# A change to a kernel

A Trainium2 kernel in raw Bass. Each change is traced through the code before it is run; then its result is given, and at the end why.

## The inputs

The reference program's inputs, by name, type and shape:

~~~text
x: float32 [16, 100, 512]
ctx_1024: float32 [16, 722, 512]
mask_BxSxS2_ff0: float32 [16, 100, 722]
g_xattn: float32 [1]
g_ffn: float32 [1]
L0_xattn_Wq: float32 [512, 512]
L0_xattn_bq: float32 [512]
L0_xattn_Wk: float32 [512, 512]
L0_xattn_bk: float32 [512]
L0_xattn_Wv: float32 [512, 512]
L0_xattn_bv: float32 [512]
L0_xattn_Wo: float32 [512, 512]
L0_xattn_bo: float32 [512]
L0_ffn_w1: float32 [8, 512, 1024]
L0_ffn_b1: float32 [8, 1024]
L0_ffn_w2: float32 [8, 1024, 1024]
L0_ffn_b2: float32 [8, 1024]
L0_ffn_w3: float32 [8, 1024, 512]
L0_ffn_b3: float32 [8, 512]
L0_ffn_gate_w: float32 [512, 8]
L0_ffn_gate_b: float32 [8]
~~~

## The kernel

This version passes the check below. Parts that the changes do not touch are left out, as marked.

~~~python
from contextlib import ExitStack
import numpy as np
import concourse.bass as bass
from concourse import mybir
F32 = mybir.dt.float32
F32R = mybir.dt.float32r
I32 = mybir.dt.int32
U32 = mybir.dt.uint32
ALU = mybir.AluOpType
ACT = mybir.ActivationFunctionType
AX = mybir.AxisListType
P = 128
B, S, D = 16, 100, 512
T = 722
H, HD = 16, 32
DT = D // P
# ... lines 17 to 19 left out
TT = 121
TP = NT * TT
HALF = T // 2
EVEN = HALF + HALF % 2
HALVES = [(0, EVEN), (EVEN, EVEN)]
SCALE = float(HD) ** -0.5
EPS = 1e-5
# ... lines 27 to 45 stand in the diff
EARLIER, IN_ALL = 64, 128
def build(nc, x, ctx_in, mask, g_x, g_f, wq, bq, wk, bk, wv, bv, wo, bo,
          w1, b1, w2, b2, w3, b3, gw, gb, out):
    xs_dram = nc.dram_tensor("expert_in_rows", [ROWS, ROW], F32, kind="Internal").ap()
    top = ExitStack()
    with top:
        def sb(stack, name, shape, dt=F32):
            return stack.enter_context(nc.sbuf_tensor(name, shape, dt))
        def sem(name):
            return top.enter_context(nc.semaphore(name))
        bank_rows = top.enter_context(nc.psum_tensor("bank_rows", [P, 8, 512], F32))
# ... lines 57 to 74 stand in the diff
    bk_loaded = sem("bk_loaded")
    small_loaded = sem("small_loaded")
# ... lines 77 to 81 left out
    ident_step = sem("ident_step")
    pads_zero = sem("pads_zero")
# ... lines 84 to 89 stand in the diff
    xln_loaded = sem("xln_loaded")
    xres_loaded = sem("xres_loaded")
# ... lines 92 to 126 left out
    y_ready = sem("y_ready")
# ... lines 128 to 140 left out
    mem = ExitStack()
    with mem:
        wq_sb = sb(mem, "wq_sb", [P, DT, D])
        wo_sb = sb(mem, "wo_sb", [P, DT, D])
        wk_hl = [sb(mem, f"wk_{n}", [P, DT, D], F32R) for n in ("high", "low")]
        wv_hl = [sb(mem, f"wv_{n}", [P, DT, D], F32R) for n in ("high", "low")]
# ... lines 147 to 157 left out
        ctx_t = [sb(mem, f"ctx_t_{n}", [P, DT, TP], F32R) for n in ("high", "low")]
        k_t = sb(mem, "k_t", [P, DT, 2, 2 * EVEN], F32R)
        v_sb = sb(mem, "v_sb", [TT, NT, H, 2, HD], F32R)
        q_pad = [sb(mem, f"q_pad_{n}", [P, DT, HQ, S], F32R) for n in ("high", "low")]
# ... lines 162 to 181 left out
        before = sb(mem, "before", [S, S])
# ... lines 183 to 185 left out
        next_row = sb(mem, "next_row", [P, E])
# ... lines 187 to 196 left out
        either = sb(mem, "either", [S, E])
        row_of = sb(mem, "row_of", [S, E])
# ... lines 199 to 216 stand in the diff
            pads = (ctx_sb[96:TT, NT - 1, :], eps[:], q_pad[0][:].bitcast(F32), q_pad[1][:].bitcast(F32),
                    probs[:, :, T:TP])
            for k, (pad, value) in enumerate(zip(pads, (0.0, EPS, 0.0, 0.0, 0.0))):
                nc.gpsimd.memset(pad, value).then_inc(pads_zero, 1)
                pool.wait_ge(pads_zero, k + 1)
            nc.gpsimd.memset(ident[:], 0.0).then_inc(ident_step, 1)
            pool.wait_ge(ident_step, 1)
            nc.gpsimd.affine_select(out=ident[:], in_=ident[:], compare_op=ALU.not_equal, fill=1.0,
                                    base=0, pattern=[[-1, P]], channel_multiplier=1).then_inc(ident_step, 1)
            nc.gpsimd.memset(filling[:], 0.0).then_inc(fill_step, 1)
            pool.wait_ge(fill_step, 1)
            for t in range(TPB):
                nc.gpsimd.iota(filling[:, t, D:D + 1].bitcast(I32), [[0, 1]], base=B * S + t * P,
                               channel_multiplier=1).then_inc(fill_step, 1)
                pool.wait_ge(fill_step, t + 2)
# ... lines 232 to 240 stand in the diff
            for dst, value in ((before, 0.0), (ones, 1.0), (up_to, 1.0)):
                nc.gpsimd.memset(dst[:], value).then_inc(route_consts, 1)
                made += 1
                pool.wait_ge(route_consts, made)
            nc.gpsimd.affine_select(out=before[:], in_=before[:], compare_op=ALU.is_ge, fill=1.0,
                                    base=0, pattern=[[-1, S]], channel_multiplier=1).then_inc(route_consts, 1)
            made += 1
            pool.wait_ge(route_consts, made)
# ... lines 249 to 254 stand in the diff
                pool.sem_inc(scatter_go, 1)
                for k in range(2):
                    nc.gpsimd.indirect_dma_start(
                        out=xs_dram, out_offset=bass.IndirectOffsetOnAxis(ap=pair_row[:, k:k + 1], axis=0),
                        in_=x2[:, k, :], in_offset=None).then_inc(rows_scattered, 16)
            with pool.Fori(0, B) as b:
                scatter(b)
            pool.wait_ge(rows_scattered, 32 * B)
        @block.sync
        def _(sp):
            def load_ctx(n):
                src = batch_rows(ctx_in, n)
                for i in range(NT):
                    rows = min(TT, T - i * TT)
                    sp.dma_start(ctx_sb[0:rows, i, :], src[i * TT:i * TT + rows, :]).then_inc(ctx_loaded, 16)
# ... lines 270 to 630 left out
        def _(dve):
# ... lines 632 to 775 left out
            def make_table():
                done = [0]
                def then(ins):
                    done[0] += 1
                    ins.then_inc(table_step, 1)
# ... lines 781 to 801 stand in the diff
                    for i in range(0 if b is None else 4, NT):
# ... lines 803 to 848 left out
            dve.wait_ge(route_consts, ROUTE_CONSTS)
# ... lines 850 to 855 left out
CHUNKS_OF = (DT, HT, HT // 2)
EARLY = 5
AHEAD = [(0, k, 0) for k in range(CHUNKS_OF[0])] + [(1, k, 0) for k in range(EARLY)]
# ... lines 859 to 874 stand in the diff
    xs_transposed = sem("xs_transposed")
    xs_hi = sem("xs_hi")
    xs_lo = sem("xs_lo")
    h1_ready = sem("h1_ready")
# ... lines 879 to 881 left out
    h2_ready = sem("h2_ready")
# ... lines 883 to 903 stand in the diff
        xs_sb = sb(mem, "xs_sb", [P, TPB, ROW])
        next_number = sb(mem, "next_number", [P, TPB], U32)
        next_weight = sb(mem, "next_weight", [P, TPB])
# ... lines 907 to 917 stand in the diff
        def before_in_stage(i, ahead):
            if ahead:
                return AHEAD[i - STAGES] if i >= STAGES else None
            if i >= STAGES:
                return IN_BLOCK[i - STAGES]
            which, k, of_next = IN_BLOCK[i - STAGES]
            return which, k, of_next - 1
# ... lines 925 to 939 stand in the diff
                last = before_in_stage(i, ahead)
                if last is not None:
                    sp.wait_ge(chunk_lo[last[0]], CHUNKS_OF[last[0]] * (n + last[2]) + last[1] + 1)
                rows, _, kt = chunk_source(which, k)
                src = as_rows((w1, w2, w3)[which][bass.ds(e, 1), rows, :]).rearrange("(t p) n -> p t n", p=P)
# ... lines 945 to 969 stand in the diff
                if has_next:
                    e_next, row_next = expert(n + 1), first_row_of(n + 1)
                for i, (_, _, of_next) in enumerate(IN_BLOCK):
# ... lines 973 to 995 stand in the diff
                pool.sem_inc(pool_go, 1)
            def read_carried(n):
# ... lines 998 to 1000 left out
                nc.gpsimd.tensor_copy(next_number[:], xs_sb[:, :, D].bitcast(U32)).then_inc(carried_loaded, 1)
# ... lines 1002 to 1036 stand in the diff
        def _(pe):
            def transpose_rows(n):
                pe.wait_ge(xs_loaded, 16 * n + 16)
                for t in range(TPB):
                    if not (isinstance(n, int) and n == 0):
                        pe.wait_ge(xs_lo, TPB * (n - 1) + t + 1)
                    for c in range(DT):
                        last = nc.tensor.transpose(xt_bank[t][:, c * P:(c + 1) * P],
                                                   xs_sb[:, t, c * P:(c + 1) * P], ident[:])
                    last.then_inc(xs_transposed, 1)
            def hidden(n, layer):
                src, kt = hidden_input(layer)
                w = w_hl[layer]
                ready, g_done, hi_done, lo_done = layer_sems[layer]
# ... lines 1051 to 1054 left out
                for m, k in tiles:
                    if k == 0 and m >= 4:
                        pe.wait_ge(g_done, HT * n + m - 3)
                    elif k == 0 and layer == 1:
                        pe.wait_ge(h1_gelu, HT * n + m + 5)
                    if m == 0:
                        pe.wait_ge(chunk_lo[layer], CHUNKS_OF[layer] * n + k + 1)
                        if layer == 1:
                            pe.wait_ge(h1_lo, HT * n + k + 1)
                    for s, (a, c) in enumerate(PRODUCTS):
                        last = nc.tensor.matmul(mm_bank[m % 4][:, 0:BLOCK], w[a][:, k, m * P:(m + 1) * P],
                                                src[c][:, k, :], start=(k == 0 and s == 0),
                                                stop=(k == kt - 1 and s == 2))
                    if k == kt - 1:
                        last.then_inc(ready, 1)
# ... lines 1070 to 1076 stand in the diff
                            pe.wait_ge(h2_lo, HT * n + k + 1)
                        for s, (a, c) in enumerate(PRODUCTS):
                            last = nc.tensor.matmul(y_bank[t][:], h_hl[1][a][:, k, t * P:(t + 1) * P],
# ... lines 1080 to 1094 stand in the diff
            src = stage[:, place_in_ring(i, ahead)[0], :].rearrange("p (t n) -> p t n", t=kt)
            return src, w_hl[which][0][:, tiles, :], w_hl[which][1][:, tiles, :]
        def numbers(part):
            return [IN_BLOCK.index(c) for c in part]
        @block.scalar
        def _(act):
# ... lines 1101 to 1107 stand in the diff
                nc.scalar.activation(hi, src, ACT.Copy).then_inc(chunk_hi[which], 1)
            def rows_high(n):
                for t in range(TPB):
                    act.wait_ge(xs_transposed, TPB * n + t + 1)
                    src = xt_bank[t][:].rearrange("p (c s) -> p c s", c=DT)
                    nc.scalar.activation(xs_t[0][:, :, t * P:(t + 1) * P], src, ACT.Copy).then_inc(xs_hi, 1)
            def bias_of(n, layer, m):
                if isinstance(n, int):
                    return biases[:, n % 2, layer, m:m + 1]
                return biases[:, bass.ds(n % 2, 1), layer, m:m + 1].rearrange("p a b -> p (a b)")
            def gelu_tile(n, layer, m):
                ready, g_done, hi_done, lo_done = layer_sems[layer]
                act.wait_ge(ready, HT * n + m + 1)
                if m >= 2:
                    act.wait_ge(lo_done, HT * n + m - 1)
                elif layer == 1:
                    act.wait_ge(h1_lo, HT * n + HT - 1 + m)
                elif m == 0:
                    act.wait_ge(h2_lo, HT * n)
                nc.scalar.activation(gelu[:, m % 2, :], mm_bank[m % 4][:, 0:BLOCK], ACT.Gelu,
                                     bias=bias_of(n, layer, m)).then_inc(g_done, 1)
            def body(n, has_next):
                act.wait_ge(bias_loaded, 32 * n + 32)
                second_rest = numbers(SECOND_REST)
                for m in range(HT):
                    gelu_tile(n, 0, m)
                    if m % 2 and m // 2 < len(second_rest):
                        chunk_high(n, second_rest[m // 2])
                for m, i in enumerate(numbers(THIRD_AND_NEXT)):
                    gelu_tile(n, 1, m)
                    if m % 2 == 0 or has_next:
                        chunk_high(n, i)
                if has_next:
# ... lines 1141 to 1154 stand in the diff
                which, k, of_next = (AHEAD if ahead else IN_BLOCK)[i]
                dve.wait_ge(chunk_hi[which], CHUNKS_OF[which] * (n + of_next) + k + 1)
                src, hi, lo = chunk_places(i, ahead)
                nc.vector.tensor_tensor(lo, src, hi.bitcast(F32), ALU.subtract).then_inc(chunk_lo[which], 1)
            def rows_low(n):
                for t in range(TPB):
                    dve.wait_ge(xs_hi, TPB * n + t + 1)
                    src = xt_bank[t][:].rearrange("p (c s) -> p c s", c=DT)
                    at = slice(t * P, (t + 1) * P)
                    nc.vector.tensor_tensor(xs_t[1][:, :, at], src, xs_t[0][:, :, at].bitcast(F32),
                                            ALU.subtract).then_inc(xs_lo, 1)
            def split_tile(n, layer, m):
                ready, g_done, hi_done, lo_done = layer_sems[layer]
                hi, lo = (h_hl[layer][a][:, m, :] for a in (0, 1))
                dve.wait_ge(g_done, HT * n + m + 1)
                nc.vector.tensor_copy(hi, gelu[:, m % 2, :]).then_inc(hi_done, 1)
# ... lines 1171 to 1181 stand in the diff
                for m in range(HT):
                    split_tile(n, 0, m)
                    if m % 2 and m // 2 < len(second_rest):
                        chunk_low(n, second_rest[m // 2])
                for m, i in enumerate(numbers(THIRD_AND_NEXT)):
                    split_tile(n, 1, m)
                    if m % 2 == 0 or has_next:
                        chunk_low(n, i)
                if has_next:
                    rows_low(n + 1)
# ... lines 1192 to 1204 stand in the diff
        "L0_ffn_w3", "L0_ffn_b3", "L0_ffn_gate_w", "L0_ffn_gate_b"]
# ... lines 1206 to 1223 left out
~~~

## The check

Each version is built for the chip and then run in the instruction-level simulator with its race detector on. The run must end, and the outputs must be finite and agree with the reference within bounds. A version can fail by a data race, a semaphore race, a deadlock, NaN or inf, wrong values, a read of memory that it has not written, or a refusal by the build. The simulator fills memory that was never written with NaN and refuses most reads of bytes that still belong to an earlier tile.

## Change 1, to the kernel above

~~~diff
--- before.py
+++ after.py
@@ -27,19 +27,22 @@
 E, HID = 8, 1024
 HT = HID // P
 BLOCK = 256
-NBLOCKS = (2 * B * S + E * (BLOCK - 1)) // BLOCK
-REGION = B * S + BLOCK
+UNITS = (2 * B * S + E * (P - 1)) // P
+NSMALL = E
+NBIG = (UNITS - NSMALL) // 2
+REGION = -(-B * S // P) * P
 SPARE_ROW = E * REGION
 ROWS = SPARE_ROW + BLOCK
 ROW = D + 2
-MAXB = -(-B * S // BLOCK)
+MAXB = -(-B * S // P)
+MAXPAIRS = MAXB // 2
 TPB = BLOCK // P
 BIG = float(np.finfo(np.float32).max)
 PRODUCTS = ((0, 0), (0, 1), (1, 0))
 SCORE_BUFS = 3
 LN_STEPS = 6
 PADS = 5
-ROUTE_CONSTS = 12
+ROUTE_CONSTS = 14
 STEP_EITHER = 11
 ROUTE_STEPS = STEP_EITHER + 10
 HELD_AFTER = (5, 6)
@@ -57,18 +60,17 @@
         banks = [bank_rows[:, i, :] for i in range(8)]
         ident = sb(top, "ident", [P, P])
         filling = sb(top, "filling", [P, TPB, ROW])
-        expert_end = sb(top, "expert_end", [1, E], I32)
-        block_expert = sb(top, "block_expert", [1, NBLOCKS], I32)
-        block_row = sb(top, "block_row", [1, NBLOCKS], I32)
-        attention(nc, sb, sem, bank_rows, banks, ident, filling, expert_end, block_expert, block_row,
+        block_expert = sb(top, "block_expert", [1, NSMALL + NBIG], I32)
+        block_row = sb(top, "block_row", [1, NSMALL + NBIG], I32)
+        attention(nc, sb, sem, bank_rows, banks, ident, filling, block_expert, block_row,
                   xs_dram, x, ctx_in, mask, g_x, g_f, wq, bq, wk, bk, wv, bv, wo, bo, gw, gb, out)
-        experts(nc, sb, sem, banks, ident, filling, expert_end, block_expert, block_row,
+        experts(nc, sb, sem, banks, ident, filling, block_expert, block_row,
                 xs_dram, w1, b1, w2, b2, w3, b3, out)
 def batch_rows(a, n):
     return a[n] if isinstance(n, int) else a[bass.ds(n, 1), :, :].rearrange("a s d -> (a s) d")
 def out_rows(out, n):
     return out[n * S:(n + 1) * S, :] if isinstance(n, int) else out[bass.ds(n * S, S), :]
-def attention(nc, sb, sem, bank_rows, banks, ident, filling, expert_end, block_expert, block_row,
+def attention(nc, sb, sem, bank_rows, banks, ident, filling, block_expert, block_row,
               xs_dram, x, ctx_in, mask, g_x, g_f, wq, bq, wk, bk, wv, bv, wo, bo, gw, gb, out):
     score_bank, pt_bank, o_bank = banks[0:4], banks[4:6], banks[6:8]
     score_pair = [bank_rows[0:S, 2 * k:2 * k + 2, :] for k in range(2)]
@@ -84,6 +86,7 @@
     gates_ready = sem("gates_ready")
     fill_step = sem("fill_step")
     spare_filled = sem("spare_filled")
+    regions_filled = sem("regions_filled")
     route_consts = sem("route_consts")
     ctx_loaded = sem("ctx_loaded")
     mask_loaded = sem("mask_loaded")
@@ -199,18 +202,25 @@
         row_pick = sb(mem, "row_pick", [S, 2, E])
         row_f = sb(mem, "row_f", [S, 2])
         pair_row = sb(mem, "pair_row", [S, 2], U32)
-        block_rows_below = sb(mem, "block_rows_below", [1, E, MAXB])
-        block_id = sb(mem, "block_id", [1, NBLOCKS, E])
-        block_start = sb(mem, "block_start", [1, NBLOCKS])
+        rows_below = sb(mem, "rows_below", [1, E, MAXB])
+        pair_below = sb(mem, "pair_below", [1, E, MAXPAIRS])
+        big_id = sb(mem, "big_id", [1, NBIG, E])
+        big_start = sb(mem, "big_start", [1, NBIG])
+        small_id = sb(mem, "small_id", [1, NSMALL])
         pairs_of = sb(mem, "pairs_of", [1, E])
         over = sb(mem, "over", [1, E, MAXB])
-        blocks_of = sb(mem, "blocks_of", [1, E])
-        blocks_end = sb(mem, "blocks_end", [1, E])
+        over_pair = sb(mem, "over_pair", [1, E, MAXPAIRS])
+        units_of = sb(mem, "units_of", [1, E])
+        blocks_of = sb(mem, "blocks_of", [1, 2, E])
+        blocks_end = sb(mem, "blocks_end", [1, 2, E])
         up_to = sb(mem, "up_to", [1, E, E])
-        blocks_to = sb(mem, "blocks_to", [1, E, E])
+        blocks_to = sb(mem, "blocks_to", [1, 2, E, E])
         shift = sb(mem, "shift", [1, E])
-        ended = sb(mem, "ended", [1, 2, NBLOCKS, E])
-        table_f = sb(mem, "table_f", [1, 3, NBLOCKS])
+        ended = sb(mem, "ended", [1, 2, NBIG, E])
+        table_f = sb(mem, "table_f", [1, 3, NBIG])
+        small_f = sb(mem, "small_f", [1, 7, NSMALL])
+        small_ended = sb(mem, "small_ended", [1, 4, NSMALL, E])
+        pair_step = sb(mem, "pair_step", [1, E - 1])
         block = mem.enter_context(nc.Block())
         @block.gpsimd
         def _(pool):
@@ -232,9 +242,11 @@
             made = 0
             for dst, pattern, step in ((expert_id, [[1, E]], 0), (first_row, [[REGION, E]], 0),
                                        (next_row, [[REGION, E]], 0), (token, [[0, 1]], 1),
-                                       (block_rows_below, [[0, E], [BLOCK, MAXB]], 0),
-                                       (block_id, [[1, NBLOCKS], [0, E]], 0), (block_start, [[BLOCK, NBLOCKS]], 0)):
-                nc.gpsimd.iota(dst[:], pattern, base=0, channel_multiplier=step,
+                                       (rows_below, [[0, E], [P, MAXB]], 0),
+                                       (pair_below, [[0, E], [BLOCK, MAXPAIRS]], 0),
+                                       (big_id, [[1, NBIG], [0, E]], 0), (big_start, [[BLOCK, NBIG]], 0),
+                                       (small_id, [[1, NSMALL]], 0)):
+                nc.gpsimd.iota(dst[:], pattern, base=P if dst is pair_below else 0, channel_multiplier=step,
                                allow_small_or_imprecise_dtypes=True).then_inc(route_consts, 1)
                 made += 1
                 pool.wait_ge(route_consts, made)
@@ -249,6 +261,10 @@
             nc.gpsimd.affine_select(out=up_to[:], in_=up_to[:], compare_op=ALU.is_ge, fill=0.0,
                                     base=0, pattern=[[1, E], [-1, E]], channel_multiplier=0).then_inc(route_consts, 1)
             assert made + 1 == ROUTE_CONSTS
+            for e in range(E):
+                pool.dma_start(xs_dram[e * REGION:(e + 1) * REGION, :].rearrange("(t p) d -> p t d", p=P),
+                               filling[:, 0:1, :].broadcast_to([P, REGION // P, ROW])).then_inc(regions_filled, 16)
+            pool.wait_ge(regions_filled, 16 * E)
             def scatter(b):
                 pool.wait_ge(route_step, ROUTE_STEPS * b + ROUTE_STEPS)
                 pool.wait_ge(x2_copied, b + 1)
@@ -781,21 +797,51 @@
                     dve.wait_ge(table_step, done[0])
                 def across(ap, n):
                     return ap.rearrange("p (o a) -> p o a", o=1).broadcast_to([ap.shape[0], n, ap.shape[1]])
-                then(nc.vector.tensor_copy(expert_end[:], next_row[0:1, :]))
+                def down(ap, n):
+                    return ap.rearrange("p (a o) -> p a o", o=1).broadcast_to([1, ap.shape[1], n])
                 then(nc.vector.tensor_tensor(pairs_of[:], next_row[0:1, :], first_row[0:1, :], ALU.subtract))
-                then(nc.vector.tensor_tensor(over[:], pairs_of[:].rearrange("p (e o) -> p e o", o=1).broadcast_to([1, E, MAXB]),
-                                             block_rows_below[:], ALU.is_gt))
-                then(nc.vector.reduce_sum(blocks_of[:], over[:], AX.X))
-                then(nc.vector.tensor_tensor(blocks_to[:], across(blocks_of[:], E), up_to[:], ALU.mult))
+                then(nc.vector.tensor_tensor(over[:], down(pairs_of[:], MAXB), rows_below[:], ALU.is_gt))
+                then(nc.vector.tensor_tensor(over_pair[:], down(pairs_of[:], MAXPAIRS), pair_below[:], ALU.is_gt))
+                then(nc.vector.reduce_sum(units_of[:], over[:], AX.X))
+                then(nc.vector.reduce_sum(blocks_of[:, 0], over_pair[:], AX.X))
+                then(nc.vector.scalar_tensor_tensor(blocks_of[:, 1], blocks_of[:, 0], -2.0, units_of[:],
+                                                    ALU.mult, ALU.add))
+                for a in range(2):
+                    then(nc.vector.tensor_tensor(blocks_to[:, a], across(blocks_of[:, a], E), up_to[:], ALU.mult))
                 then(nc.vector.reduce_sum(blocks_end[:], blocks_to[:], AX.X))
-                then(nc.vector.tensor_tensor(ended[:, 0], across(blocks_end[:], NBLOCKS), block_id[:], ALU.is_le))
+                after, is_after, half_unit, expert_s, expert_p, row_s, row_p = (small_f[:, k, :] for k in range(7))
+                then(nc.vector.tensor_scalar(after, small_id[:], blocks_end[:, 1, E - 1:E], None, ALU.subtract))
+                then(nc.vector.tensor_scalar(is_after, after, 0.0, None, ALU.is_ge))
+                then(nc.vector.tensor_scalar(half_unit, after, float(2 * NBIG), 0.5, ALU.add, ALU.mult))
+                then(nc.vector.tensor_tensor(small_ended[:, 0], across(blocks_end[:, 1], NSMALL),
+                                             down(small_id[:], E), ALU.is_le))
+                then(nc.vector.tensor_tensor(small_ended[:, 1], across(blocks_end[:, 0], NSMALL),
+                                             down(half_unit, E), ALU.is_le))
+                then(nc.vector.tensor_scalar(shift[:], blocks_of[:, 0], -float(BLOCK), float(REGION), ALU.mult, ALU.add))
+                then(nc.vector.tensor_tensor(pair_step[:], blocks_of[:, 0, 1:E], blocks_of[:, 0, 0:E - 1], ALU.subtract))
+                then(nc.vector.tensor_scalar(pair_step[:], pair_step[:], float(BLOCK), float(REGION), ALU.mult, ALU.add))
+                then(nc.vector.tensor_tensor(small_ended[:, 2, :, 0:E - 1], small_ended[:, 0, :, 0:E - 1],
+                                             across(pair_step[:], NSMALL), ALU.mult))
+                then(nc.vector.tensor_scalar(small_ended[:, 2, :, E - 1:E], small_ended[:, 0, :, E - 1:E],
+                                             float(REGION), None, ALU.mult))
+                then(nc.vector.tensor_tensor(small_ended[:, 3], small_ended[:, 1], across(shift[:], NSMALL), ALU.mult))
+                then(nc.vector.reduce_sum(small_f[:, 3:7, :], small_ended[:], AX.X))
+                then(nc.vector.scalar_tensor_tensor(row_p, half_unit, float(BLOCK), row_p, ALU.mult, ALU.add))
+                then(nc.vector.scalar_tensor_tensor(row_s, blocks_of[:, 0, 0:1].broadcast_to([1, NSMALL]),
+                                                    float(BLOCK), row_s, ALU.mult, ALU.add))
+                for of_odd, of_pair in ((expert_s, expert_p), (row_s, row_p)):
+                    then(nc.vector.tensor_tensor(of_pair, of_pair, of_odd, ALU.subtract))
+                    then(nc.vector.tensor_tensor(of_pair, of_pair, is_after, ALU.mult))
+                    then(nc.vector.tensor_tensor(of_odd, of_odd, of_pair, ALU.add))
+                then(nc.vector.tensor_scalar(block_expert[:, 0:NSMALL], expert_s, float(E - 1), None, ALU.min))
+                then(nc.vector.tensor_scalar(block_row[:, 0:NSMALL], row_s, float(SPARE_ROW), None, ALU.min))
+                then(nc.vector.tensor_tensor(ended[:, 0], across(blocks_end[:, 0], NBIG), big_id[:], ALU.is_le))
                 then(nc.vector.reduce_sum(table_f[:, 0, :], ended[:, 0], AX.X))
-                then(nc.vector.tensor_scalar(block_expert[:], table_f[:, 0, :], float(E - 1), None, ALU.min))
-                then(nc.vector.tensor_scalar(shift[:], blocks_of[:], -float(BLOCK), float(REGION), ALU.mult, ALU.add))
-                then(nc.vector.tensor_tensor(ended[:, 1], ended[:, 0], across(shift[:], NBLOCKS), ALU.mult))
+                then(nc.vector.tensor_scalar(block_expert[:, NSMALL:], table_f[:, 0, :], float(E - 1), None, ALU.min))
+                then(nc.vector.tensor_tensor(ended[:, 1], ended[:, 0], across(shift[:], NBIG), ALU.mult))
                 then(nc.vector.reduce_sum(table_f[:, 1, :], ended[:, 1], AX.X))
-                then(nc.vector.tensor_tensor(table_f[:, 2, :], table_f[:, 1, :], block_start[:], ALU.add))
-                then(nc.vector.tensor_scalar(block_row[:], table_f[:, 2, :], float(SPARE_ROW), None, ALU.min))
+                then(nc.vector.tensor_tensor(table_f[:, 2, :], table_f[:, 1, :], big_start[:], ALU.add))
+                then(nc.vector.tensor_scalar(block_row[:, NSMALL:], table_f[:, 2, :], float(SPARE_ROW), None, ALU.min))
             def between(b, n):
                 if n is not None:
                     dve.wait_ge(xln_loaded, 16 * n + 16)
@@ -859,16 +905,16 @@
 SECOND_REST = [(1, k, 0) for k in range(EARLY, CHUNKS_OF[1])]
 THIRD_AND_NEXT = [c for k in range(CHUNKS_OF[2]) for c in ((2, k, 0), (0, k, 1))]
 NEXT_SECOND = [(1, k, 1) for k in range(EARLY)]
-ROWS_AT_START = (2, 3)
 IN_BLOCK = SECOND_REST + THIRD_AND_NEXT + NEXT_SECOND
 STAGES = 4
 ROWS_BEFORE = len(SECOND_REST) + 6
-def experts(nc, sb, sem, banks, ident, filling, expert_end, block_expert, block_row,
+def experts(nc, sb, sem, banks, ident, filling, block_expert, block_row,
             xs_dram, w1, b1, w2, b2, w3, b3, out):
     mm_bank, y_bank, xt_bank = banks[0:4], banks[4:6], banks[6:8]
     chunk_loaded = [sem(f"chunk_loaded_{i}") for i in range(STAGES)]
     chunk_hi = [sem(f"w{i}_hi") for i in (1, 2, 3)]
     chunk_lo = [sem(f"w{i}_lo") for i in (1, 2, 3)]
+    plain_loaded = [[sem(f"plain_w{i}_loaded_{k}") for k in range(2)] for i in (1, 2, 3)]
     bias_loaded = sem("bias_loaded")
     b3_loaded = sem("b3_loaded")
     xs_loaded = sem("xs_loaded")
@@ -883,21 +929,41 @@
     h2_gelu = sem("h2_gelu")
     h2_hi = sem("h2_hi")
     h2_lo = sem("h2_lo")
+    small_xs_loaded = [sem(f"small_xs_loaded_{k}") for k in range(2)]
+    small_bias_loaded = [sem(f"small_bias_loaded_{k}") for k in range(2)]
+    small_transposed = sem("small_transposed")
+    small_xt = sem("small_xt")
+    small_hidden = sem("small_hidden")
+    small_gelu = sem("small_gelu")
     y_ready = sem("ye_ready")
     carried_loaded = sem("carried_loaded")
     carried_step = sem("carried_step")
+    small_carried = sem("small_carried")
     y_biased = sem("y_biased")
     y_weighed = sem("y_weighed")
     pool_go = sem("pool_go")
     small_go = sem("small_go")
-    first_tail_filled = sem("first_tail_filled")
-    tails_filled = sem("tails_filled")
     rows_added = sem("rows_added")
     layer_sems = ((h1_ready, h1_gelu, h1_hi, h1_lo), (h2_ready, h2_gelu, h2_hi, h2_lo))
     mem = ExitStack()
     with mem:
-        w_hl = [[sb(mem, f"w{i}_{n}", [P, kt, cols], F32R) for n in ("high", "low")]
-                for i, (kt, cols) in enumerate(((DT, HID), (HT, HID), (HT, D)), start=1)]
+        start = -(-nc.sbuf_base // 32) * 32
+        shapes = ((DT, HID), (HT, HID), (HT, D))
+        at = [start]
+        for kt, cols in shapes:
+            at += [at[-1] + kt * cols * 4, at[-1] + 2 * kt * cols * 4]
+        h_at = at[-1]
+        sb(mem, "arena", [P, (h_at + 4 * HT * BLOCK * 4 - start) // 4 + 8])
+        def placed(name, shape, dt, offset):
+            return nc.alloc_sbuf_tensor_at(name, shape, dt, offset=offset)
+        w_hl = [[placed(f"w{i + 1}_{n}", [P, *shapes[i]], F32R, at[2 * i + a]) for a, n in enumerate(("high", "low"))]
+                for i in range(3)]
+        plain = [[placed(f"plain_w{i + 1}_{a}", [P, *shapes[i]], F32, at[2 * i + a]) for a in range(2)]
+                 for i in range(3)]
+        h_hl = [[placed(f"h{i + 1}_{n}", [P, HT, BLOCK], F32R, h_at + (2 * i + a) * HT * BLOCK * 4)
+                 for a, n in enumerate(("high", "low"))] for i in range(2)]
+        small_h = [placed(f"small_h{i + 1}", [P, HT, P], F32, h_at + i * HT * P * 4) for i in range(2)]
+        small_x = placed("small_x", [P, 2, DT, P], F32, h_at + HT * BLOCK * 4)
         stage = sb(mem, "stage", [P, STAGES, HID])
         biases = sb(mem, "biases", [P, 2, 2, HT])
         b3_sb = sb(mem, "b3_sb", [P, D])
@@ -907,11 +973,11 @@
         number = sb(mem, "number", [P, TPB], U32)
         weight = sb(mem, "weight", [P, TPB])
         xs_t = [sb(mem, f"xs_t_{n}", [P, DT, BLOCK], F32R) for n in ("high", "low")]
-        h_hl = [[sb(mem, f"h{i}_{n}", [P, HT, BLOCK], F32R) for n in ("high", "low")] for i in (1, 2)]
         gelu = sb(mem, "gelu", [P, 2, BLOCK])
         y_biased_sb = sb(mem, "y_biased_sb", [P, TPB, D])
         y_sb = sb(mem, "y_sb", [P, TPB, D])
         block = mem.enter_context(nc.Block())
+        SMALL_HIDDEN = 2 * HT
         def place_in_ring(i, ahead):
             at = i if ahead else len(AHEAD) + i
             return at % STAGES, at // STAGES
@@ -925,15 +991,13 @@
         def chunk_source(which, k):
             kt = 1 if which < 2 else 2
             return slice(k * kt * P, (k + 1) * kt * P), slice(k * kt, (k + 1) * kt), kt
-        def tail_rows(end):
-            return xs_dram[bass.ds(end, BLOCK), :].rearrange("(t p) d -> p t d", p=P)
         def as_rows(ap):
             return ap.rearrange("a k n -> (a k) n")
         @block.sync
         def _(sp):
             def expert(n):
-                return sp.value_load(block_expert[0:1, n:n + 1] if isinstance(n, int)
-                                     else block_expert[0:1, bass.ds(n, 1)], min_val=0, max_val=E - 1)
+                at = slice(NSMALL + n, NSMALL + n + 1) if isinstance(n, int) else bass.ds(n + NSMALL, 1)
+                return sp.value_load(block_expert[0:1, at], min_val=0, max_val=E - 1)
             def load_chunk(n, e, i, ahead=False):
                 which, k, of_next = (AHEAD if ahead else IN_BLOCK)[i]
                 stage_no, _ = place_in_ring(i, ahead)
@@ -945,25 +1009,30 @@
                 dst = stage[:, stage_no, :].rearrange("p (t n) -> p t n", t=kt)
                 sp.dma_start(dst, src).then_inc(chunk_loaded[stage_no], 16)
             def first_row_of(n):
-                return sp.value_load(block_row[0:1, n:n + 1] if isinstance(n, int)
-                                     else block_row[0:1, bass.ds(n, 1)], min_val=0, max_val=SPARE_ROW)
-            def load_small(n, e, row):
+                at = slice(NSMALL + n, NSMALL + n + 1) if isinstance(n, int) else bass.ds(n + NSMALL, 1)
+                return sp.value_load(block_row[0:1, at], min_val=0, max_val=SPARE_ROW)
+            def load_biases(n, e, loaded):
+                for i, vec in enumerate((b1, b2)):
+                    sp.dma_start(biases_of(n)[:, i, :],
+                                 vec[bass.ds(e, 1), :, :].rearrange("a p t -> (a p) t")).then_inc(loaded, 16)
+            def load_rows(n, e, row):
                 if not (isinstance(n, int) and n == 0):
                     sp.wait_ge(h1_gelu, HT * (n - 1) + 1)
                     sp.sem_inc(small_go, 1)
                     sp.wait_ge(xs_transposed, TPB * n)
                     sp.wait_ge(carried_loaded, 2 * n)
-                    sp.wait_ge(tails_filled, 16 * E)
+                else:
+                    sp.wait_ge(small_transposed, NSMALL)
+                    sp.wait_ge(small_carried, 2 * NSMALL)
                 src = xs_dram[bass.ds(row, BLOCK), :].rearrange("(t p) d -> p t d", p=P)
                 sp.dma_start(xs_sb[:], src).then_inc(xs_loaded, 16)
-                for i, vec in enumerate((b1, b2)):
-                    sp.dma_start(biases_of(n)[:, i, :],
-                                 vec[bass.ds(e, 1), :, :].rearrange("a p t -> (a p) t")).then_inc(bias_loaded, 16)
+                if isinstance(n, int) and n == 0:
+                    sp.wait_ge(small_gelu, SMALL_HIDDEN * (NSMALL - 1))
+                load_biases(n, e, bias_loaded)
             def biases_of(n):
                 return biases[:, n % 2] if isinstance(n, int) else biases[:, bass.ds(n % 2, 1)].rearrange("p a i t -> p (a i) t")
             def load_b3(n, e):
-                if not (isinstance(n, int) and n == 0):
-                    sp.wait_ge(y_biased, TPB * n)
+                sp.wait_ge(y_biased, NSMALL + TPB * n)
                 sp.dma_start(b3_sb[:], b3[bass.ds(e, 1), :].broadcast_to([P, D])).then_inc(b3_loaded, 16)
             def loads(n, has_next):
                 e_now = expert(n)
@@ -973,23 +1042,60 @@
                     if i == len(SECOND_REST):
                         load_b3(n, e_now)
                     if i == ROWS_BEFORE and has_next:
-                        load_small(n + 1, e_next, row_next)
+                        load_rows(n + 1, e_next, row_next)
                     if not of_next:
                         load_chunk(n, e_now, i)
                     elif has_next:
                         load_chunk(n, e_next, i)
-            e = expert(0)
-            row = first_row_of(0)
-            end = sp.value_load(expert_end[0:1, bass.ds(e, 1)], min_val=0, max_val=SPARE_ROW)
-            sp.dma_start(tail_rows(end), filling[:]).then_inc(first_tail_filled, 16)
-            for i in range(len(AHEAD)):
-                if i == ROWS_AT_START[0]:
-                    sp.wait_ge(first_tail_filled, 16)
-                    load_small(0, e, row)
+            def small_expert(j):
+                return sp.value_load(block_expert[0:1, j:j + 1], min_val=0, max_val=E - 1)
+            def load_small_rows(j, e):
+                row = sp.value_load(block_row[0:1, j:j + 1], min_val=0, max_val=SPARE_ROW)
+                if j >= 2:
+                    sp.wait_ge(small_transposed, j - 1)
+                    sp.wait_ge(small_carried, 2 * (j - 1))
+                sp.dma_start(xs_sb[:, j % 2, :], xs_dram[bass.ds(row, P), :]).then_inc(small_xs_loaded[j % 2], 16)
+                if j >= 2:
+                    sp.wait_ge(small_gelu, SMALL_HIDDEN * (j - 1))
+                load_biases(j, e, small_bias_loaded[j % 2])
+            def load_plain(j, e, which):
+                src = as_rows((w1, w2, w3)[which][bass.ds(e, 1), :, :]).rearrange("(t p) n -> p t n", p=P)
+                sp.dma_start(plain[which][j % 2][:], src).then_inc(plain_loaded[which][j % 2], 16)
+            def load_small_b3(j, e):
+                sp.wait_ge(y_biased, j)
+                sp.dma_start(b3_sb[:], b3[bass.ds(e, 1), :].broadcast_to([P, D])).then_inc(b3_loaded, 16)
+            e = [small_expert(j) for j in range(2)]
+            for j in range(2):
+                if j == 0:
+                    load_plain(j, e[j], 0)
+                    load_small_rows(j, e[j])
+                else:
+                    load_small_rows(j, e[j])
+                    load_plain(j, e[j], 0)
+                load_plain(j, e[j], 1)
+                if j == 0:
+                    sp.dma_start(b3_sb[:], b3[bass.ds(e[0], 1), :].broadcast_to([P, D])).then_inc(b3_loaded, 16)
+                load_plain(j, e[j], 2)
+            for j in range(2, NSMALL):
+                e_now, e_before = small_expert(j), small_expert(j - 1)
+                sp.wait_ge(small_hidden, SMALL_HIDDEN * (j - 2) + HT)
+                load_plain(j, e_now, 0)
+                sp.wait_ge(small_hidden, SMALL_HIDDEN * (j - 1))
+                load_plain(j, e_now, 1)
+                load_small_b3(j - 1, e_before)
+                load_small_rows(j, e_now)
+                sp.wait_ge(y_ready, j - 1)
+                load_plain(j, e_now, 2)
+            e_last, e, row = small_expert(NSMALL - 1), expert(0), first_row_of(0)
+            for i in range(STAGES):
                 load_chunk(0, e, i, ahead=True)
-            with sp.Fori(0, NBLOCKS - 1) as n:
+            load_small_b3(NSMALL - 1, e_last)
+            load_rows(0, e, row)
+            for i in range(STAGES, len(AHEAD)):
+                load_chunk(0, e, i, ahead=True)
+            with sp.Fori(0, NBIG - 1) as n:
                 loads(n, True)
-            loads(NBLOCKS - 1, False)
+            loads(NBIG - 1, False)
         @block.gpsimd
         def _(pool):
             def go():
@@ -1002,35 +1108,55 @@
                 nc.gpsimd.tensor_copy(next_weight[:], xs_sb[:, :, D + 1]).then_inc(carried_loaded, 1)
             def take_carried(n):
                 pool.wait_ge(carried_loaded, 2 * n + 2)
-                pool.wait_ge(rows_added, 16 * TPB * n)
+                pool.wait_ge(rows_added, 16 * (NSMALL + TPB * n))
                 go()
                 nc.gpsimd.tensor_copy(number[:], next_number[:]).then_inc(carried_step, 1)
                 nc.gpsimd.tensor_copy(weight[:], next_weight[:]).then_inc(carried_step, 1)
             def add_rows(n):
                 for t in range(TPB):
                     pool.wait_ge(carried_step, 2 * n + 2)
-                    pool.wait_ge(y_biased, TPB * n + t + 1)
+                    pool.wait_ge(y_biased, NSMALL + TPB * n + t + 1)
                     go()
                     nc.gpsimd.tensor_scalar(y_sb[:, t, :], y_biased_sb[:, t, :], weight[:, t:t + 1], None,
                                             ALU.mult).then_inc(y_weighed, 1)
-                    pool.wait_ge(y_weighed, TPB * n + t + 1)
-                    pool.wait_ge(rows_added, 16 * (TPB * n + t))
+                    pool.wait_ge(y_weighed, NSMALL + TPB * n + t + 1)
+                    pool.wait_ge(rows_added, 16 * (NSMALL + TPB * n + t))
                     go()
                     nc.gpsimd.indirect_dma_start(
                         out=out, out_offset=bass.IndirectOffsetOnAxis(ap=number[:, t:t + 1], axis=0),
                         in_=y_sb[:, t, :], in_offset=None, compute_op=ALU.add).then_inc(rows_added, 16)
+            def read_small(j):
+                t = j % 2
+                pool.wait_ge(small_xs_loaded[j % 2], 16 * (j // 2) + 16)
+                if j >= 2:
+                    pool.wait_ge(rows_added, 16 * (j - 1))
+                nc.gpsimd.tensor_copy(number[:, t:t + 1], xs_sb[:, t, D:D + 1].bitcast(U32)).then_inc(small_carried, 1)
+                nc.gpsimd.tensor_copy(weight[:, t:t + 1], xs_sb[:, t, D + 1:D + 2]).then_inc(small_carried, 1)
+            def add_small(j):
+                t = j % 2
+                pool.wait_ge(small_carried, 2 * j + 2)
+                pool.wait_ge(y_biased, j + 1)
+                nc.gpsimd.tensor_scalar(y_sb[:, t, :], y_biased_sb[:, t, :], weight[:, t:t + 1], None,
+                                        ALU.mult).then_inc(y_weighed, 1)
+                pool.wait_ge(y_weighed, j + 1)
+                if j > 0:
+                    pool.wait_ge(rows_added, 16 * j)
+                nc.gpsimd.indirect_dma_start(
+                    out=out, out_offset=bass.IndirectOffsetOnAxis(ap=number[:, t:t + 1], axis=0),
+                    in_=y_sb[:, t, :], in_offset=None, compute_op=ALU.add).then_inc(rows_added, 16)
+            read_small(0)
+            for j in range(NSMALL):
+                if j + 1 < NSMALL:
+                    read_small(j + 1)
+                add_small(j)
             read_carried(0)
             take_carried(0)
-            pool.wait_ge(chunk_lo[1], CHUNKS_OF[1])
-            for e in range(E):
-                end = pool.value_load(expert_end[0:1, e:e + 1], min_val=e * REGION, max_val=e * REGION + B * S)
-                pool.dma_start(tail_rows(end), filling[:]).then_inc(tails_filled, 16)
-            with pool.Fori(0, NBLOCKS - 1) as n:
+            with pool.Fori(0, NBIG - 1) as n:
                 read_carried(n + 1)
                 add_rows(n)
                 take_carried(n + 1)
-            add_rows(NBLOCKS - 1)
-            pool.wait_ge(rows_added, 16 * TPB * NBLOCKS)
+            add_rows(NBIG - 1)
+            pool.wait_ge(rows_added, 16 * (NSMALL + TPB * NBIG))
         def hidden_input(layer):
             return (xs_t, DT) if layer == 0 else (h_hl[0], HT)
         @block.tensor
@@ -1070,7 +1196,7 @@
             def output(n):
                 for t in range(TPB):
                     if t == 0:
-                        pe.wait_ge(y_biased, TPB * n)
+                        pe.wait_ge(y_biased, NSMALL + TPB * n)
                     for k in range(HT):
                         if t == 0:
                             pe.wait_ge(chunk_lo[2], CHUNKS_OF[2] * n + k // 2 + 1)
@@ -1080,15 +1206,56 @@
                                                     w_hl[2][c][:, k, :], start=(k == 0 and s == 0),
                                                     stop=(k == HT - 1 and s == 2))
                     last.then_inc(y_ready, 1)
-            transpose_rows(0)
-            with pe.Fori(0, NBLOCKS - 1) as n:
+            def small_transpose(j):
+                pe.wait_ge(small_xs_loaded[j % 2], 16 * (j // 2) + 16)
+                for c in range(DT):
+                    last = nc.tensor.transpose(xt_bank[j % 2][:, c * P:(c + 1) * P],
+                                               xs_sb[:, j % 2, c * P:(c + 1) * P], ident[:])
+                last.then_inc(small_transposed, 1)
+            def small_layer(j, layer):
+                kt = shapes[layer][0]
+                if layer == 0:
+                    pe.wait_ge(small_xt, j + 1)
+                for m in range(HT):
+                    done = SMALL_HIDDEN * j + HT * layer + m
+                    if done >= 4:
+                        pe.wait_ge(small_gelu, done - 3)
+                    for k in range(kt):
+                        if m == 0 and k == 0:
+                            pe.wait_ge(plain_loaded[layer][j % 2], 16 * (j // 2) + 16)
+                        if m == 0 and layer == 1:
+                            pe.wait_ge(small_gelu, SMALL_HIDDEN * j + k + 1)
+                        src = small_x[:, j % 2, k, :] if layer == 0 else small_h[0][:, k, :]
+                        last = nc.tensor.matmul(mm_bank[m % 4][:, 0:P], plain[layer][j % 2][:, k, m * P:(m + 1) * P],
+                                                src, start=(k == 0), stop=(k == kt - 1))
+                    last.then_inc(small_hidden, 1)
+            def small_output(j):
+                if j >= 2:
+                    pe.wait_ge(y_biased, j - 1)
+                for k in range(HT):
+                    if k == 0:
+                        pe.wait_ge(plain_loaded[2][j % 2], 16 * (j // 2) + 16)
+                    pe.wait_ge(small_gelu, SMALL_HIDDEN * j + HT + k + 1)
+                    last = nc.tensor.matmul(y_bank[j % 2][:], small_h[1][:, k, :], plain[2][j % 2][:, k, :],
+                                            start=(k == 0), stop=(k == HT - 1))
+                last.then_inc(y_ready, 1)
+            small_transpose(0)
+            for j in range(NSMALL):
+                small_layer(j, 0)
+                small_layer(j, 1)
+                if j + 1 < NSMALL:
+                    small_transpose(j + 1)
+                else:
+                    transpose_rows(0)
+                small_output(j)
+            with pe.Fori(0, NBIG - 1) as n:
                 hidden(n, 0)
                 hidden(n, 1)
                 transpose_rows(n + 1)
                 output(n)
-            hidden(NBLOCKS - 1, 0)
-            hidden(NBLOCKS - 1, 1)
-            output(NBLOCKS - 1)
+            hidden(NBIG - 1, 0)
+            hidden(NBIG - 1, 1)
+            output(NBIG - 1)
         def chunk_places(i, ahead):
             which, k, _ = (AHEAD if ahead else IN_BLOCK)[i]
             _, tiles, kt = chunk_source(which, k)
@@ -1101,7 +1268,8 @@
             def chunk_high(n, i, ahead=False):
                 which, k, of_next = (AHEAD if ahead else IN_BLOCK)[i]
                 if k == 0 and not ahead:
-                    act.wait_ge((h1_ready, h2_ready, y_ready)[which], (HT, HT, TPB)[which] * (n + of_next))
+                    done = (h1_ready, h2_ready, y_ready)[which]
+                    act.wait_ge(done, (HT, HT, TPB)[which] * (n + of_next) + (NSMALL if which == 2 else 0))
                 stage_no, loads = place_in_ring(i, ahead)
                 act.wait_ge(chunk_loaded[stage_no], 16 * (len(IN_BLOCK) // STAGES * n + loads + 1))
                 src, hi, _ = chunk_places(i, ahead)
@@ -1141,14 +1309,24 @@
                     rows_high(n + 1)
                     for i in numbers(NEXT_SECOND):
                         chunk_high(n, i)
+            def small_gelu_tile(j, layer, m):
+                act.wait_ge(small_hidden, SMALL_HIDDEN * j + HT * layer + m + 1)
+                nc.scalar.activation(small_h[layer][:, m, :], mm_bank[m % 4][:, 0:P], ACT.Gelu,
+                                     bias=bias_of(j, layer, m)).then_inc(small_gelu, 1)
             nc.scalar.preload_act_table_set("gelu_and_others")
-            for i in range(len(AHEAD)):
-                if i == ROWS_AT_START[1]:
-                    rows_high(0)
+            for j in range(NSMALL):
+                act.wait_ge(small_bias_loaded[j % 2], 32 * (j // 2) + 32)
+                for layer in range(2):
+                    for m in range(HT):
+                        small_gelu_tile(j, layer, m)
+                        if j == NSMALL - 1 and layer == 1 and m % 2 == 1:
+                            chunk_high(0, m // 2, ahead=True)
+            rows_high(0)
+            for i in range(CHUNKS_OF[0], len(AHEAD)):
                 chunk_high(0, i, ahead=True)
-            with act.Fori(0, NBLOCKS - 1) as n:
+            with act.Fori(0, NBIG - 1) as n:
                 body(n, True)
-            body(NBLOCKS - 1, False)
+            body(NBIG - 1, False)
         @block.vector
         def _(dve):
             def chunk_low(n, i, ahead=False):
@@ -1171,11 +1349,11 @@
                 dve.wait_ge(hi_done, HT * n + m + 1)
                 nc.vector.tensor_tensor(lo, gelu[:, m % 2, :], hi.bitcast(F32), ALU.subtract).then_inc(lo_done, 1)
             def bias_rows(n):
-                dve.wait_ge(b3_loaded, 16 * n + 16)
+                dve.wait_ge(b3_loaded, 16 * (NSMALL + n) + 16)
                 for t in range(TPB):
-                    dve.wait_ge(y_ready, TPB * n + t + 1)
+                    dve.wait_ge(y_ready, NSMALL + TPB * n + t + 1)
                     if t == 0:
-                        dve.wait_ge(y_weighed, TPB * n)
+                        dve.wait_ge(y_weighed, NSMALL + TPB * n)
                     nc.vector.tensor_tensor(y_biased_sb[:, t, :], y_bank[t][:], b3_sb[:], ALU.add).then_inc(y_biased, 1)
             def body(n, has_next):
                 second_rest = numbers(SECOND_REST)
@@ -1192,13 +1370,30 @@
                     for i in numbers(NEXT_SECOND):
                         chunk_low(n, i)
                 bias_rows(n)
-            for i in range(len(AHEAD)):
-                if i == ROWS_AT_START[1]:
+            def small_copy(j):
+                dve.wait_ge(small_transposed, j + 1)
+                nc.vector.tensor_copy(small_x[:, j % 2, :, :],
+                                      xt_bank[j % 2][:].rearrange("p (c s) -> p c s", c=DT)).then_inc(small_xt, 1)
+            def small_bias(j):
+                dve.wait_ge(b3_loaded, 16 * j + 16)
+                dve.wait_ge(y_ready, j + 1)
+                if j >= 2:
+                    dve.wait_ge(y_weighed, j - 1)
+                nc.vector.tensor_tensor(y_biased_sb[:, j % 2, :], y_bank[j % 2][:], b3_sb[:], ALU.add).then_inc(y_biased, 1)
+            small_copy(0)
+            for j in range(NSMALL):
+                if j + 1 < NSMALL:
+                    small_copy(j + 1)
+                else:
+                    for i in range(CHUNKS_OF[0]):
+                        chunk_low(0, i, ahead=True)
                     rows_low(0)
-                chunk_low(0, i, ahead=True)
-            with dve.Fori(0, NBLOCKS - 1) as n:
+                    for i in range(CHUNKS_OF[0], len(AHEAD)):
+                        chunk_low(0, i, ahead=True)
+                small_bias(j)
+            with dve.Fori(0, NBIG - 1) as n:
                 body(n, True)
-            body(NBLOCKS - 1, False)
+            body(NBIG - 1, False)
 _INS = ["x", "ctx_1024", "mask_BxSxS2_ff0", "g_xattn", "g_ffn",
         "L0_xattn_Wq", "L0_xattn_bq", "L0_xattn_Wk", "L0_xattn_bk", "L0_xattn_Wv", "L0_xattn_bv",
         "L0_xattn_Wo", "L0_xattn_bo", "L0_ffn_w1", "L0_ffn_b1", "L0_ffn_w2", "L0_ffn_b2",
~~~

### Trace

1. Hunks in order.
- Constants: `UNITS` = 4216 // 128 = 32, `NSMALL` = 8, `NBIG` = 12, `REGION` = 1664, `MAXB` = 13, `MAXPAIRS` = 6, `ROUTE_CONSTS` = 14.
- `build`: `expert_end` goes; the tables `block_expert` and `block_row` become [1, 20].
- Attention: semaphore `regions_filled`; new one-partition route tensors; nine iotas; eight region-fill DMAs from `filling` into `xs_dram`.
- `make_table`: small-block and big-block tables on the vector engine.
- `experts`: new semaphores; an arena in which `plain`, `w_hl`, `h_hl`, `small_h`, `small_x` overlap.
- Sync, gpsimd, tensor, scalar, vector queues: a prologue of 8 blocks of 128 rows, then 12 blocks of 256; counts of `y_ready`, `y_biased`, `y_weighed`, `rows_added`, `b3_loaded` move by `NSMALL`. The tail fills go.

2. Constants. Iotas 9, memsets 3, selects 2 make 14; `made` is 13 at `assert made + 1 == ROUTE_CONSTS`. `pair_below` has base 128 and step 256: 128, 384, ..., 1408. With 129 pairs the unit count is 2 and the pair count 1; with 257, 3 and 1; with 385, 4 and 2. So `blocks_of[:, 0]` is floor(units / 2), and `blocks_of[:, 1]` is 0 or 1. At most 13 units give 6 pairs, inside `MAXPAIRS`.

3. Capacity. Let `odd` be the experts with an odd unit count, at most 8. Pairs are at most (32 - odd) / 2, so beyond 12 at most (8 - odd) / 2 remain, needing 8 - odd small slots: just those left. `half_unit` is 12 + after / 2; integer `blocks_end` <= 12.5 holds exactly when <= 12, so both halves choose the same expert, and `half_unit * 256` moves the second by 128 rows. It closes.

4. Row arithmetic. `row_p` = 256·index + sum over ended experts of (1664 - 256·pairs), which is 1664·e + 256·(local index). `row_s` starts at 256·pairs_0 and adds 1664 + 256·(pairs_{e+1} - pairs_e), giving 1664·s + 256·pairs_s, the odd last unit. With `after` >= 0 the blend replaces it by the pair values. Expert 8 gives at least 13312, clamped to `SPARE_ROW` = 13312, and 13312 + 256 = `ROWS`. The reduce [1,4,8,8] to `small_f[:, 3:7, :]` matches the names `expert_s, expert_p, row_s, row_p`. Each op goes through `then` with its wait, so in-place uses such as `pair_step` are ordered.

5. Are unused rows defined? The fill covers 13 tiles of 128 rows in each region from `filling[:, 0:1, :]`, written before under `fill_step`. `pool.wait_ge(regions_filled, 16 * E)` takes the full count of all eight before the first scatter, so no scattered row can be overwritten. Within an aligned tile the token numbers 1600 + p are distinct; the weight and data are zero. Different blocks share spare numbers, but `pool.wait_ge(rows_added, 16 * (NSMALL + TPB * n + t))` serialises their adds, as the Trainium skill asks of accumulating DMAs on the same bytes. The removed `tails_filled` waits are covered by the end of the first block, after `rows_scattered`.

6. Arena. Weights take 32 + 64 + 32 KiB and `h_hl` 32 KiB: as before, plus 32 bytes. `small_h` takes h_at to h_at + 8192, exactly h1 high; `small_x` takes 4096 bytes in h1 low. They do not overlap each other. Attention's growth is around 1.5 KiB of small tensors; its total cannot be formed.

7. Small prologue, tensor queue. j=0: `small_transpose(0)`, `small_xt` >= 1, layers, `small_transpose(1)`, output. `small_transpose(2)` rewrites `xt_bank[0]`: is copy 0 finished? `pe.wait_ge(small_xt, j + 1)` at j=0 and 1 has passed. `mm_bank[m % 4]` reuse waits `small_gelu` >= done - 3, the tile four back. Layer 1, m=0 waits 16j+1 to 16j+8, all of `small_h[0]`. `y_bank[j % 2]` waits `y_biased` >= j - 1, so block j-2 is evacuated. `small_gelu_tile(j+1, 0, 0)` rewrites `small_h[0]` only after `small_hidden` >= 16(j+1)+1, beyond layer 1 of j. `small_h[1]` is rewritten after layer 1 of j+1, which follows output j in the tensor queue; the Trainium skill says matmuls complete in program order.

8. Sync queue, j=2: `small_hidden` >= 8 frees `plain[0][0]`, >= 16 frees `plain[1][0]`, `y_biased` >= 1 frees b3, `small_transposed` >= 1 and `small_carried` >= 2 free the row slot, `small_gelu` >= 16 frees biases, `y_ready` >= 1 frees `plain[2][0]`. Is there a cycle? `y_biased` >= 1 needs output 0, behind `small_transpose(1)`, whose rows were loaded up front. `small_transpose(2)` comes after layers of block 1, preloaded. At j=7: `y_biased` >= 6 needs output 5, behind transpose 6, loaded in iteration 6. No cycle. Each reused load semaphore has one block's loads outstanding per name.

9. Handover. Sync loads four chunks, then b3 for j=7 (`y_biased` >= 7), then big rows after `small_transposed` >= 8 and `small_carried` >= 16. Pool reaches read 7 before add 6, needing its row load and `rows_added` >= 96. Tensor issues `transpose_rows(0)` before output 7; its rows do not need output 7. Scalar writes w1 high, memory of `plain[0][0]`, after layer-1 tiles of j=7, so block 6 has read it. Vector writes w1 low, `plain[0][1]`, after `chunk_hi`, which follows all layer-0 matmuls of j=7. w2 chunks come after every layer-1 tile. w3 chunk 0 waits `y_ready` >= 8. Sync chunk 4 waits `chunk_lo[0]` >= 1; vector does chunks 0 to 3 before `rows_low(0)`, so it progresses.

10. h overlap: `split_tile(0, 0, m)` writes h1 high where `small_h` was read by layer 1 of j=7 and by output 7. It follows `h1_gelu` >= 1, which follows `h1_ready`, behind output 7 in tensor order. h1 low over `small_x` closes likewise. `mm_bank` for big block 0: output 7 waited `small_gelu` >= 128.

11. Pool. `number[:, t]` is rewritten at j after `rows_added` >= 16(j-1), so DMA j-2 has landed; that also frees `y_sb[:, t]`. `take_carried(0)` waits 128. `y_biased_sb` waits `y_weighed` >= j-1, then 8 + 2n. Last: 16·(8 + 24) = 512 = 32 adds. `add_small` omits `go()`; the purpose of that increment is not shown, but `small_carried` and `y_biased` are both waited for.

12. Bias slots: big 0 uses slot 0, last used by j=6, and waits `small_gelu` >= 112. Big 1 uses slot 1 and waits `h1_gelu` >= 1, behind all j=7 gelus on scalar. Middle trip n=5: `b3_loaded` waits 16·13 + 16 = 224, the 14th load, which is 8 + 5 + 1. It closes.

13. Legality: fp32 operands to matmul and transpose, PSUM read by vector and scalar only, outputs of at most 512 fp32. Sync makes many unrolled `value_load` calls; register handling is not shown, nor is the semaphore total, nor the left-out first lines of `hidden` and `read_carried`.

14. Weighing: no fault was reached. The riskiest access is the overwrite of `plain` by split weights at the handover; `act.wait_ge(small_hidden, SMALL_HIDDEN * j + HT * layer + m + 1)` and the `NSMALL` term in the `y_ready` wait close it. What remains is a possible build refusal over space or registers. The forecast is a pass.

Verdict before the run: it passes the check (chance of passing: 77 in 100).

### Result

The version passed the check. It also gave the right result on a Trainium2 chip.

## Why change 1 passed

A near version failed with a semaphore race:

~~~text
SemaphoreRace: PE (I-4387) waits for semaphore $200 small_xs_loaded >= 16, which can be met by SP (I-3311) (incremented it to 16) and also by SP (I-3352) (incremented it to 32): on hardware the wait may pass after either.
~~~

From that version to this one:

~~~diff
--- before.py
+++ after.py
@@ -930,5 +930,6 @@
     h2_hi = sem("h2_hi")
     h2_lo = sem("h2_lo")
-    small_xs_loaded = sem("small_xs_loaded")
+    small_xs_loaded = [sem(f"small_xs_loaded_{k}") for k in range(2)]
+    small_bias_loaded = [sem(f"small_bias_loaded_{k}") for k in range(2)]
     small_transposed = sem("small_transposed")
     small_xt = sem("small_xt")
@@ -1011,8 +1012,8 @@
                 at = slice(NSMALL + n, NSMALL + n + 1) if isinstance(n, int) else bass.ds(n + NSMALL, 1)
                 return sp.value_load(block_row[0:1, at], min_val=0, max_val=SPARE_ROW)
-            def load_biases(n, e):
+            def load_biases(n, e, loaded):
                 for i, vec in enumerate((b1, b2)):
                     sp.dma_start(biases_of(n)[:, i, :],
-                                 vec[bass.ds(e, 1), :, :].rearrange("a p t -> (a p) t")).then_inc(bias_loaded, 16)
+                                 vec[bass.ds(e, 1), :, :].rearrange("a p t -> (a p) t")).then_inc(loaded, 16)
             def load_rows(n, e, row):
                 if not (isinstance(n, int) and n == 0):
@@ -1028,5 +1029,5 @@
                 if isinstance(n, int) and n == 0:
                     sp.wait_ge(small_gelu, SMALL_HIDDEN * (NSMALL - 1))
-                load_biases(n, e)
+                load_biases(n, e, bias_loaded)
             def biases_of(n):
                 return biases[:, n % 2] if isinstance(n, int) else biases[:, bass.ds(n % 2, 1)].rearrange("p a i t -> p (a i) t")
@@ -1054,14 +1055,11 @@
                     sp.wait_ge(small_transposed, j - 1)
                     sp.wait_ge(small_carried, 2 * (j - 1))
-                sp.dma_start(xs_sb[:, j % 2, :], xs_dram[bass.ds(row, P), :]).then_inc(small_xs_loaded, 16)
+                sp.dma_start(xs_sb[:, j % 2, :], xs_dram[bass.ds(row, P), :]).then_inc(small_xs_loaded[j % 2], 16)
                 if j >= 2:
                     sp.wait_ge(small_gelu, SMALL_HIDDEN * (j - 1))
-                load_biases(j, e)
+                load_biases(j, e, small_bias_loaded[j % 2])
             def load_plain(j, e, which):
-                kt, cols = shapes[which]
                 src = as_rows((w1, w2, w3)[which][bass.ds(e, 1), :, :]).rearrange("(t p) n -> p t n", p=P)
-                for part in range(kt // DT):
-                    t = slice(part * DT, (part + 1) * DT)
-                    sp.dma_start(plain[which][j % 2][:, t, :], src[:, t, :]).then_inc(plain_loaded[which][j % 2], 16)
+                sp.dma_start(plain[which][j % 2][:], src).then_inc(plain_loaded[which][j % 2], 16)
             def load_small_b3(j, e):
                 sp.wait_ge(y_biased, j)
@@ -1130,5 +1128,5 @@
             def read_small(j):
                 t = j % 2
-                pool.wait_ge(small_xs_loaded, 16 * j + 16)
+                pool.wait_ge(small_xs_loaded[j % 2], 16 * (j // 2) + 16)
                 if j >= 2:
                     pool.wait_ge(rows_added, 16 * (j - 1))
@@ -1210,5 +1208,5 @@
                     last.then_inc(y_ready, 1)
             def small_transpose(j):
-                pe.wait_ge(small_xs_loaded, 16 * j + 16)
+                pe.wait_ge(small_xs_loaded[j % 2], 16 * (j // 2) + 16)
                 for c in range(DT):
                     last = nc.tensor.transpose(xt_bank[j % 2][:, c * P:(c + 1) * P],
@@ -1224,6 +1222,6 @@
                         pe.wait_ge(small_gelu, done - 3)
                     for k in range(kt):
-                        if m == 0 and k % DT == 0:
-                            pe.wait_ge(plain_loaded[layer][j % 2], 16 * (kt // DT * (j // 2) + k // DT + 1))
+                        if m == 0 and k == 0:
+                            pe.wait_ge(plain_loaded[layer][j % 2], 16 * (j // 2) + 16)
                         if m == 0 and layer == 1:
                             pe.wait_ge(small_gelu, SMALL_HIDDEN * j + k + 1)
@@ -1236,6 +1234,6 @@
                     pe.wait_ge(y_biased, j - 1)
                 for k in range(HT):
-                    if k % DT == 0:
-                        pe.wait_ge(plain_loaded[2][j % 2], 16 * (HT // DT * (j // 2) + k // DT + 1))
+                    if k == 0:
+                        pe.wait_ge(plain_loaded[2][j % 2], 16 * (j // 2) + 16)
                     pe.wait_ge(small_gelu, SMALL_HIDDEN * j + HT + k + 1)
                     last = nc.tensor.matmul(y_bank[j % 2][:], small_h[1][:, k, :], plain[2][j % 2][:, k, :],
@@ -1298,5 +1296,5 @@
                                      bias=bias_of(n, layer, m)).then_inc(g_done, 1)
             def body(n, has_next):
-                act.wait_ge(bias_loaded, 32 * (NSMALL + n) + 32)
+                act.wait_ge(bias_loaded, 32 * n + 32)
                 second_rest = numbers(SECOND_REST)
                 for m in range(HT):
@@ -1318,5 +1316,5 @@
             nc.scalar.preload_act_table_set("gelu_and_others")
             for j in range(NSMALL):
-                act.wait_ge(bias_loaded, 32 * j + 32)
+                act.wait_ge(small_bias_loaded[j % 2], 32 * (j // 2) + 32)
                 for layer in range(2):
                     for m in range(HT):
~~~

The place most likely to break is the completion count of loads in flight together. Sync issues the row loads of small blocks 0 and 1 up front with nothing between them that waits for the first. With one semaphore, `small_xs_loaded >= 16` could be met by either load. That is the near version's message: PE waits for 16, which SP I-3311 or SP I-3352 can meet. The Trainium skill's DMA page gives the rule: two DMAs in flight on one semaphore can fill each other's count, so each in-flight slot needs its own.

Here `.then_inc(small_xs_loaded[j % 2], 16)` and `pe.wait_ge(small_xs_loaded[j % 2], 16 * (j // 2) + 16)` give each slot one. The next load on a slot, j + 2, is issued only after `sp.wait_ge(small_transposed, j - 1)` and `sp.wait_ge(small_carried, 2 * (j - 1))`, taken at its own index, so both readers have passed their wait.

Biases are split likewise: `small_bias_loaded[j % 2]` waits for 32, the sum of two loads. `load_plain` now issues one DMA per weight, where two parts of w2 or w3 shared a semaphore and were waited for one by one. The message names only the row semaphore; the other two are likely the same fault.

The trace in hindsight. The forecast was right. Step 8 decided it, with "Each reused load semaphore has one block's loads outstanding per name", though it tested the release of buffers more closely than the counts. Step 12 followed the bias slots.

Step 5 says that different blocks share spare numbers; in the regions all tiles do come from `filling[:, 0:1, :]`, so it stands.

Steps 6 and 13 rested on left-out lines for space, registers and the semaphore total; step 11 left the purpose of `go()` open. The result settles that the build accepts the kernel and that the simulator finds no race; the chip run also gave the right result.

To carry over. When a change loads two buffers ahead, check that every DMA that can be in flight beside another has its own semaphore, or shares one only with DMAs whose full sum is waited for, as the two bias loads of a block do, and that a semaphore is reused only after its earlier waits have passed or after the increments that they count.
